# A change to a kernel

A Trainium2 kernel in raw Bass. Each change is traced through the code before it is run; then its result is given, and at the end why.

## The inputs

From the reference program:

~~~python
kernel_name = 'mk_decoder_preln_d1_seqx_r4_5ef8a4'
~~~

The reference program's inputs, by name, type and shape:

~~~text
x: float32 [16, 256, 512]
ctx_2048: float32 [16, 256, 512]
L0_attn_wq: float32 [512, 512]
L0_attn_wk: float32 [32, 512]
L0_attn_wv: float32 [32, 512]
L0_attn_wo: float32 [512, 512]
L0_attn_k_compress_w: float32 [8, 32]
L0_attn_v_compress_w: float32 [8, 32]
L0_attn_k_decompress_w: float32 [32, 8]
L0_attn_v_decompress_w: float32 [32, 8]
L0_xattn_w: float32 [512]
L0_xattn_u: float32 [512]
L0_ffn_w_gate: float32 [2048, 512]
L0_ffn_w_up: float32 [2048, 512]
L0_ffn_w_down: float32 [512, 2048]
L0_ffn_ln_weight: float32 [2048]
~~~

## The kernel

This version passes the check below.

~~~python
import numpy as np
import concourse.bass as bass
from concourse import mybir
from concourse.alu_op_type import AluOpType as ALU
fp32 = mybir.dt.float32
bf16 = mybir.dt.bfloat16
ACT = mybir.ActivationFunctionType
AX = mybir.AxisListType
B, S, D = 16, 256, 512
H, HD, MLA = 16, 32, 8
I = 2048
P = 128
NT = S // P
NC = D // P
NI = I // P
BLK = 64
QW = 3 * BLK
QE = HD + 1
QP = 3 * QE
SUM = HD + 1
ROUNDS = 2 * NC
FN = 512
NF = I // FN
MAGIC = 12582912.0
LN_EPS, RMS_EPS, QUANT_EPS, SUM_EPS = 1e-5, 1e-6, 1e-5, 1e-8
U_BOUND = 80.0
class Steps:
    def __init__(self, nc, name, engine, known, unit=1, once=False):
        self.name, self.engine, self.unit = name, engine, unit
        self.sem = nc.alloc_semaphore("s_" + name)
        self.steps, self.per_run = known.get(name, ({}, 1))
        self.base = 0 if once else unit * self.per_run
        if self.base:
            engine.sem_inc(self.sem, self.base)
        self.found, self.n, self.i, self.waited, self.most = {}, 0, 0, {}, 0
    def begin(self, i):
        self.i, self.n, self.waited = i, 0, {}
    def resume(self, i):
        self.i, self.waited = i, {}
    def done(self, instruction, label):
        self.n += 1
        self.found[label] = self.n
        self.most = max(self.most, self.n)
        instruction.then_inc(self.sem, self.unit)
    def _wait(self, other, k, back):
        rel = k - back * other.per_run
        if self.waited.get(other.name, -10**9) >= rel:
            return
        self.waited[other.name] = rel
        value = (other.i * other.per_run + rel) * other.unit + other.base
        if not isinstance(value, int) or value > other.base:
            self.engine.wait_ge(other.sem, value)
    def after(self, other, label, back=0):
        self._wait(other, other.steps.get(label, 0), back)
    def own(self):
        self._wait(self, self.n, 0)
    def earlier(self, other):
        self._wait(other, 0, 0)
    def ended(self, other, runs):
        self.engine.wait_ge(other.sem, runs * other.per_run * other.unit + other.base)
    def carry(self, spare):
        self.engine.memset(spare, 0.0)
def build(nc, a, out, scratch, kv_scratch, known):
    def sb(name, shape, dt=fp32):
        return nc.alloc_sbuf_tensor(name, shape, dt)
    ident = sb("ident", [P, P])
    ident_bf = sb("ident_bf", [P, P], bf16)
    cos_q = sb("cos_q", [P, NT, HD])
    sin_q = sb("sin_q", [P, NT, HD])
    rope_kv = sb("rope_kv", [3 * HD, S])
    blend = sb("blend", [P, NT * H * 2])
    minus_half = sb("minus_half", [P, 2])
    ln_eps = sb("ln_eps", [P, 2])
    spare = sb("spare", [P, 1])
    warm = sb("warm", [P, 1])
    wq_sb = sb("wq_sb", [P, NC, D])
    wo_sb = sb("wo_sb", [P, NC, D])
    wkv_sb = sb("wkv_sb", [P, NC, 3 * HD])
    squeeze = sb("squeeze", [3 * HD, 2 * MLA])
    grow_k = sb("grow_k", [2 * MLA, P])
    grow_v = sb("grow_v", [2 * MLA, HD])
    w_up_gate = sb("w_up_gate", [P, 2, NC, I], bf16)
    w_down = sb("w_down", [P, NI, D], bf16)
    lnw = sb("lnw", [P, I])
    wu = sb("wu", [P, 2, NC])
    wkv_s = sb("wkv_s", [P, 8, NC])
    decay_tab = sb("decay_tab", [P, NC, S])
    bonus_tab = sb("bonus_tab", [P, NC, S])
    abs_sums = sb("abs_sums", [P, 3, NC])
    abs_sum = sb("abs_sum", [P, 3])
    abs_tot = sb("abs_tot", [P, 3])
    w_mean = sb("w_mean", [P, 3])
    w_scale = sb("w_scale", [P, 3])
    ext = sb("ext", [P, 4, B])
    ext1 = sb("ext1", [P, 4])
    ext_all = sb("ext_all", [P, 4])
    grid = sb("grid", [P, 3, 2])
    wide = sb("wide", [P, 3, NC * S])
    xT, heads_T = [wide[:, k, :].rearrange("p (c s) -> p c s", c=NC) for k in (0, 1)]
    q_stack = wide[:, 1:3, :].rearrange("p k n -> p (k n)").bitcast(bf16).rearrange("p (h s) -> p h s", h=H)
    k_stack = sb("k_stack", [P, S], bf16)
    k_row = sb("k_row", [P, 2])
    k_shift = sb("k_shift", [P, 1])
    k_scale = sb("k_scale", [P, 1])
    ctx_b = sb("ctx_b", [P, NT, D])
    kv_b = sb("kv_b", [P, S + NT * HD])
    v_q = kv_b[:, S:].rearrange("p (t e) -> p t e", t=NT)
    v_win = sb("v_win", [P, NT, 3, SUM])
    prob = sb("prob", [P, 2, NT, 2, QW])
    rec = sb("rec", [P, NT * H * 2])
    tok = sb("tok", [P, NT, D])
    att_all = sb("att_all", [P, NT * H * 2 * SUM])
    att = att_all[:, :].rearrange("p (n e) -> p n e", e=SUM)
    q_rope, q_sin = [att_all[:, k * NT * H * QE:(k + 1) * NT * H * QE].rearrange("p (t h e) -> p t h e", t=NT, e=QE)
                     for k in (0, 1)]
    q_parts = [flat[:, 0:H * QP // 2].bitcast(bf16).rearrange("p (h n e) -> p h n e", h=H, n=3)
               for flat in (tok[:, :, :].rearrange("p t d -> p (t d)"),
                            prob[:, :, :, :, :].rearrange("p a b c q -> p (a b c q)"))]
    x1 = sb("x1", [P, NT, D])
    sums = sb("sums", [P, 4 * NC * S + 2 * NC * (S + 1)])
    E, Ev, G, Gv = [sums[:, k * NC * S:(k + 1) * NC * S].rearrange("p (c s) -> p c s", c=NC) for k in range(4)]
    num_state, den_state = [
        sums[:, 4 * NC * S + k * NC * (S + 1):4 * NC * S + (k + 1) * NC * (S + 1)]
        .rearrange("p (c s) -> p c s", c=NC) for k in (0, 1)]
    tok_f = sb("tok_f", [P, NT, D])
    amax = sb("amax", [P, 2, NT])
    q_tok = sb("q_tok", [P, NT, D], bf16)
    x2_new = sb("x2_new", [P, NT, D])
    x2 = sb("x2", [P, NT, D])
    qT = sb("qT", [P, NC, S], bf16)
    deq = sb("deq", [P, 2, NT])
    gated = sb("gated", [P, 2, FN])
    hid = sb("hid", [P, 2, FN])
    hid_w = sb("hid_w", [P, NT, I])
    hid_q = sb("hid_q", [P, NT, I], bf16)
    hid_T = sb("hid_T", [P, NT, NI, P], bf16)
    fs = sb("fs", [P, NT, NF + 8])
    def placed(where, at, n):
        return where[:, at:at + n]
    steps_t = x2_new[:, 0, :].rearrange("p (n s) -> p n s", n=2)
    x_in = [placed(sums, u * NT * D, NT * D).rearrange("p (t d) -> p t d", t=NT) for u in (0, 1)]
    xn_in = [placed(sums, (2 + u) * NT * D, NT * D).rearrange("p (t d) -> p t d", t=NT) for u in (0, 1)]
    xT_in = [placed(sums, (4 + u) * NC * S, NC * S).rearrange("p (c s) -> p c s", c=NC) for u in (0, 1)]
    roped_kv = [placed(att_all, u * S, S)[0:3 * HD, :] for u in (0, 1)]
    small_kv = [placed(att_all, (2 + u) * S, S)[0:2 * MLA, :] for u in (0, 1)]
    kv_raw = [placed(att_all, 4 * S + u * (S + NT * HD), S + NT * HD) for u in (0, 1)]
    stage = [hid_w[:, 0, :], hid_w[:, 1, :], hid_T[:, :, :, :].rearrange("p t c s -> p (t c s)").bitcast(fp32)]
    ln_stats = {n: (sb(f"stats_{n}", [P, NT, 6]), sb(f"mv_{n}", [P, NT, 2]), sb(f"rstd_{n}", [P, NT]))
                for n in ("u0", "u1", "att", "wkv")}
    bank = [nc.alloc_psum_tensor(f"bank{k}", [P, 512], fp32) for k in range(8)]
    bank_bf = [bank[k][:, :].bitcast(bf16) for k in range(8)]
    def in_bank(k, c):
        return bank[k][:, :].rearrange("p (c s) -> p c s", c=c)
    every = []
    def steps(name, engine, unit=1, once=False):
        every.append(Steps(nc, name, engine, known, unit, once))
        return every[-1]
    te, ve, se, ge, sy = nc.tensor, nc.vector, nc.scalar, nc.gpsimd, nc.sync
    pe_const = steps("const_pe", te)
    first_ld, ld = steps("first_loads", se, 16, True), steps("const_loads", ge, 16, True)
    wv, wa, wg = [steps("const_" + n, e, once=True) for n, e in (("dve", ve), ("act", se), ("pool", ge))]
    for dst, src in ((ident, "ident"), (rope_kv, "rope_kv"), (squeeze, "squeeze"), (grow_k, "grow_k"),
                     (grow_v, "grow_v")):
        first_ld.done(se.dma_start(dst.ap(), a[src]), src)
    first_ld.done(se.dma_start(wkv_sb[:, :, :], a["wkvT"].rearrange("(c p) n -> p c n", p=P)), "wkvT")
    for dst, src in ((ident_bf, "ident_bf"), (cos_q, "cos_q"), (sin_q, "sin_q"), (blend, "blend"),
                     (wu, "wu"), (k_row, "k_row")):
        ld.done(ge.dma_start(dst.ap(), a[src]), src)
    for dst, src in ((wq_sb, "wqT"), (wo_sb, "woT")):
        ld.done(ge.dma_start(dst[:, :, :], a[src].rearrange("(c p) n -> p c n", p=P)), src)
    ld.done(ge.dma_start(steps_t, a["steps_t"]), "steps_t")
    ld.done(ge.dma_start(lnw[:, :], a["lnw"].to_broadcast([P, I])), "lnw")
    wv.done(ve.memset(minus_half[:, :], -0.5), "half")
    wv.done(ve.memset(ln_eps[:, :], LN_EPS), "eps")
    wv.done(ve.memset(ext[:, :, :], -3.0e38), "no_ext")
    wg.after(wv, "eps")
    for e in (te, ve, se):
        e.wait_ge(first_ld.sem, first_ld.base + 16 * first_ld.per_run)
    kd = [steps(f"keys_load{u}", sy, 16) for u in (0, 1)]
    ks = [steps(f"keys_store{u}", se, 16) for u in (0, 1)]
    kr = [steps(f"keys_raw{u}", se, 16) for u in (0, 1)]
    kf, kfg = steps("keys_norm_dve", ve), steps("keys_norm_pool", ge)
    kp, kv, ka = steps("keys_pe", te), steps("keys_dve", ve), steps("keys_act", se)
    front, back_ = (*kd, kf, kfg), (*ks, *kr, kp, kv, ka)
    both = (0, 1)
    def keys_load(j):
        for s in front:
            s.begin(j)
        for u in both:
            kd[u].after(kf, f"norm{u}", back=1)
            kd[u].done(sy.dma_start(x_in[u], a["x"][j * 2 + u].rearrange("(t p) d -> p t d", p=P)), "x")
    def keys_norm():
        for u in both:
            st, mv, rs = ln_stats[f"u{u}"]
            kf.after(kd[u], "x")
            kf.after(kfg, f"rstd{u}", back=1)
            for t in range(NT):
                kf.done(ve.bn_stats(st[:, t, :], x_in[u][:, t, :]), "bn")
            kf.own()
            kf.carry(spare[:, :])
            for t in range(NT):
                kf.done(ve.bn_aggr(mv[:, t, :], st[:, t, :]), f"mv{u}")
            kfg.after(kf, f"mv{u}")
            kfg.after(kf, f"norm{u}", back=1)
            kfg.done(ge.tensor_tensor(rs[:, :], mv[:, :, 1], ln_eps[:, :], op=ALU.add), "var")
            kfg.own()
            kfg.done(ge.tensor_tensor(rs[:, :], rs[:, :], minus_half[:, :], op=ALU.pow), f"rstd{u}")
    def keys_apply():
        for u in both:
            st, mv, rs = ln_stats[f"u{u}"]
            kf.after(kfg, f"rstd{u}")
            kf.after(kp, f"xT{u}", back=0 if kp.n else 1)
            for t in range(NT):
                kf.done(ve.tensor_scalar(xn_in[u][:, t, :], x_in[u][:, t, :], mv[:, t, 0:1],
                                         rs[:, t:t + 1], ALU.subtract, ALU.mult), f"norm{u}")
    def keys_transpose(ahead):
        for u in both:
            kp.after(kf, f"norm{u}", back=ahead)
            kp.after(ka, f"xT{u}", back=1)
            for c in range(NC):
                for t in range(NT):
                    last = te.transpose(in_bank(4 * u + c // 2, 2)[:, c % 2, t * P:(t + 1) * P],
                                        xn_in[u][:, t, c * P:(c + 1) * P], ident[:, :])
                if c % 2:
                    kp.done(last, f"xT{u}" if c > 2 else f"half{u}")
        for u in both:
            ka.after(ks[u], "xT", back=1)
            ka.after(kp, f"kv{u}", back=1)
            for n, label in ((0, f"half{u}"), (1, f"xT{u}")):
                ka.after(kp, label)
                ka.done(se.copy(xT_in[u][:, 2 * n:2 * n + 2, :], in_bank(4 * u + n, 2)), label)
    def keys_project(j):
        for u in both:
            ks[u].after(ka, f"xT{u}")
            ks[u].done(se.dma_start(scratch[j * 2 + u], xT_in[u]), "xT")
            kp.after(ka, f"xT{u}")
            kp.after(kv, f"min{u}", back=1)
            for c in range(NC):
                last = te.matmul(bank[4 * u + 2][0:3 * HD, 0:S], wkv_sb[:, c, :], xT_in[u][:, c, :],
                                 start=c == 0, stop=c == NC - 1)
            kp.done(last, f"kv{u}")
        for u in both:
            kv.after(kp, f"kv{u}")
            kv.done(ve.tensor_tensor(roped_kv[u], bank[4 * u + 2][0:3 * HD, 0:S], rope_kv[:, :], op=ALU.mult),
                    f"roped{u}")
            kp.after(kv, f"roped{u}")
            kp.done(te.matmul(bank[4 * u + 3][0:2 * MLA, 0:S], squeeze[:, :], roped_kv[u], start=True, stop=True),
                    f"small{u}")
            ka.after(kp, f"small{u}")
            ka.done(se.copy(small_kv[u], bank[4 * u + 3][0:2 * MLA, 0:S]), f"small{u}")
    def keys_raw(j):
        for u in both:
            kp.after(ka, f"small{u}")
            kp.done(te.matmul(bank[4 * u + 2][:, 0:S], grow_k[:, :], small_kv[u], start=True, stop=True), f"k{u}")
            for t in range(NT):
                last = te.matmul(bank[4 * u + 3][:, t * HD:(t + 1) * HD], small_kv[u][:, t * P:(t + 1) * P],
                                 grow_v[:, :], start=t == 0, stop=True, skip_group_check=True)
            kp.done(last, f"v{u}")
        for u in both:
            b = j * 2 + u
            kv.after(kr[u], "raw", back=1)
            for n, (src, dst, rows) in enumerate(((bank[4 * u + 2][:, 0:S], kv_raw[u][:, 0:S], HD),
                                                  (bank[4 * u + 3][:, 0:NT * HD], kv_raw[u][:, S:], P))):
                kv.after(kp, "kv"[n] + f"{u}")
                kv.after(wv, "no_ext")
                kv.done(ve.tensor_copy(dst, src), f"raw{u}")
                kv.done(ve.tensor_reduce(ext[0:rows, 2 * n, bass.ds(b, 1)], src[0:rows], AX.X, ALU.max), "max")
                kv.done(ve.tensor_reduce(ext[0:rows, 2 * n + 1, bass.ds(b, 1)], src[0:rows], AX.X, ALU.min,
                                         negate=True), f"min{u}")
    def keys_store(j):
        for u in both:
            kr[u].after(kv, f"raw{u}")
            kr[u].done(se.dma_start(kv_scratch[j * 2 + u], kv_raw[u]), "raw")
    mats = [a["wgT"].rearrange("(c p) n -> c p n", p=P), a["wuT"].rearrange("(c p) n -> c p n", p=P),
            a["wdT"].rearrange("(k c p) n -> k p c n", p=P, c=NI // NC)]
    stage_as_loaded = [stage[0], stage[1], stage[2].rearrange("p (c n) -> p c n", n=D)]
    md, td = [[steps(f"{n}_loads{m}", sy, 16) for m in range(3)] for n in ("mean", "tern")]
    ma, ta, tv = steps("mean_act", se), steps("tern_act", se), steps("tern_dve", ve)
    def mean_load(m, k):
        md[m].after(ma, f"abs{m}", back=1)
        md[m].done(sy.dma_start(stage_as_loaded[m], mats[m][k]), "load")
    def mean_sum(m, k):
        ma.after(md[m], "load")
        ma.done(se.activation(stage[m], stage[m], ACT.Abs, accum_out=abs_sums[:, m, bass.ds(k, 1)]), f"abs{m}")
    def tern_load(m, k):
        td[m].after(tv, f"clip{m}", back=1)
        td[m].done(sy.dma_start(stage_as_loaded[m], mats[m][k]), "load")
    def tern_scale(m):
        ta.after(td[m], "load")
        ta.done(se.activation(stage[m], stage[m], ACT.Copy, scale=w_scale[:, m:m + 1]), f"scaled{m}")
    def tern_round(m, k):
        tv.after(ta, f"scaled{m}")
        tv.done(ve.tensor_scalar(stage[m], stage[m], MAGIC, MAGIC, ALU.add, ALU.subtract), f"round{m}")
        dst = w_up_gate[:, m, k, :] if m < 2 else \
            w_down[:, :, :].rearrange("p (k c) n -> p k (c n)", k=NC)[:, k, :]
        tv.own()
        tv.done(ve.tensor_scalar(dst, stage[m], 1.0, -1.0, ALU.min, ALU.max), f"clip{m}")
    def keys_run(j, k, second, ahead):
        for s in front:
            s.begin(j)
        for s in back_:
            s.begin(j)
        for s in (*td, ta, tv) if second else (*md, ma):
            s.begin(k)
        if ahead:
            keys_load(j + 1)
        for m in range(3):
            (tern_load if second else mean_load)(m, k)
        keys_transpose(int(ahead))
        keys_project(j)
        if ahead:
            keys_norm()
        if ahead:
            keys_apply()
        keys_raw(j)
        for m in range(3):
            if second:
                tern_scale(m)
                tern_round(m, k)
            else:
                mean_sum(m, k)
        keys_store(j)
    keys_load(0)
    keys_norm()
    keys_apply()
    with nc.Fori(0, NC) as j:
        keys_run(j, j, False, True)
    sc = {n: wkv_s[:, k, :] for k, n in enumerate(("grow", "neg_grow", "decay", "u", "h", "neg_h"))}
    for s in (wv, wa, pe_const):
        s.ended(ld, 1)
    w_, u_ = wu[:, 0, :], wu[:, 1, :]
    wv.done(ve.tensor_scalar(sc["grow"], w_, 0.0, None, ALU.max), "grow")
    wv.own()
    wv.done(ve.tensor_scalar(sc["neg_grow"], sc["grow"], -1.0, None, ALU.mult), "neg_grow")
    wv.done(ve.tensor_scalar(sc["decay"], w_, 0.0, None, ALU.min), "min")
    wv.done(ve.tensor_scalar(sc["u"], u_, U_BOUND, -U_BOUND, ALU.min, ALU.max), "u")
    wv.own()
    wv.done(ve.tensor_scalar(sc["h"], sc["u"], 0.5, None, ALU.mult), "h")
    wv.done(ve.tensor_scalar(sc["neg_h"], sc["u"], -0.5, None, ALU.mult), "neg_h")
    wv.done(ve.memset(v_win[:, :, :, :], 0.0), "v0")
    wv.own()
    wv.done(ve.memset(v_win[0:BLK, :, 0, HD:SUM], 1.0), "v1")
    wv.done(ve.memset(v_win[:, :, 1, HD:SUM], 1.0), "v2")
    wv.done(ve.memset(v_win[BLK:P, :, 2, HD:SUM], 1.0), "v3")
    wa.after(wv, "v3")
    wa.done(se.activation(sc["decay"], sc["decay"], ACT.Exp), "decay")
    for c in range(NC):
        wa.done(se.activation(decay_tab[:, c, :], steps_t[:, 0, :], ACT.Exp, scale=sc["neg_grow"][:, c:c + 1],
                              bias=sc["neg_h"][:, c:c + 1]), "decay_tab")
        wa.done(se.activation(bonus_tab[:, c, :], steps_t[:, 1, :], ACT.Exp, scale=sc["neg_grow"][:, c:c + 1],
                              bias=sc["h"][:, c:c + 1]), "bonus_tab")
    wv.ended(ma, NC)
    wv.done(ve.tensor_reduce(abs_sum[:, :], abs_sums[:, :, :], AX.X, ALU.add), "abs_sum")
    wg.after(wv, "abs_sum")
    wg.done(ge.partition_all_reduce(abs_tot[:, :], abs_sum[:, :], P, bass.bass_isa.ReduceOp.add), "abs_tot")
    wv.after(wg, "abs_tot")
    wv.done(ve.tensor_scalar(w_mean[:, :], abs_tot[:, :], 1.0 / (I * D), QUANT_EPS, ALU.mult, ALU.max), "mean")
    wv.own()
    wv.done(ve.reciprocal(w_scale[:, :], w_mean[:, :]), "w_scale")
    wa.after(wv, "w_scale")
    td[0].ended(ma, NC)
    last_run = B // 2 - 1
    with nc.Fori(NC, last_run) as j:
        keys_run(j, j - NC, True, True)
    keys_run(last_run, last_run - NC, True, False)
    gv, gg = steps("grid_dve", ve), steps("grid_pool", ge)
    gv.ended(kv, B // 2)
    gv.done(ve.tensor_reduce(ext1[:, :], ext[:, :, :], AX.X, ALU.max), "ext1")
    gg.after(gv, "ext1")
    gg.done(ge.partition_all_reduce(ext_all[:, :], ext1[:, :], P, bass.bass_isa.ReduceOp.max), "ext")
    gv.after(gg, "ext")
    both_ext = ext_all[:, :].rearrange("p (n m) -> p m n", m=2)
    gv.done(ve.tensor_tensor(grid[:, 0, :], both_ext[:, 0, :], both_ext[:, 1, :], op=ALU.add), "range")
    gv.own()
    gv.done(ve.tensor_scalar(grid[:, 0, :], grid[:, 0, :], 1.0 / 255.0, None, ALU.mult), "scale")
    gv.done(ve.tensor_scalar(grid[:, 2, :], both_ext[:, 1, :], -1.0, None, ALU.mult), "min")
    gv.own()
    gv.done(ve.reciprocal(grid[:, 1, :], grid[:, 0, :]), "inv")
    gv.done(ve.tensor_scalar(k_scale[:, :], grid[:, 0, 0:1], float(1.0 / np.sqrt(HD)), None, ALU.mult), "k_scale")
    gv.own()
    gv.done(ve.tensor_scalar(k_shift[:, :], grid[:, 2, 0:1], grid[:, 1, 0:1], 128.0, ALU.mult, ALU.add), "shift")
    gv.own()
    m_xT, m_x, m_ctx, m_kv = [steps(n, sy, 16) for n in ("load_xT", "load_x", "load_ctx", "load_kv")]
    pe, dve, act, pool = [steps("att_" + n, e) for n, e in (("pe", te), ("dve", ve), ("act", se), ("pool", ge))]
    wpe, wdve, wact, wpool = [steps("wkv_" + n, e) for n, e in (("pe", te), ("dve", ve), ("act", se), ("pool", ge))]
    fpe, fdve, fact, fpool = [steps("ffn_" + n, e) for n, e in (("pe", te), ("dve", ve), ("act", se), ("pool", ge))]
    f_out = [steps(f"store{t}", sy, 16) for t in range(NT)]
    att_steps = (m_xT, m_x, m_ctx, m_kv, pe, dve, act, pool)
    hand = steps("hand_x2", sy, 16)
    wkv_steps = (wpe, wdve, wact, wpool, hand)
    ffn_steps = (fpe, fdve, fact, fpool, *f_out)
    for s in (pe, act, pool, m_xT, dve):
        s.ended(kv, B // 2)
        s.ended(ka, B // 2)
        s.ended(kp, B // 2)
        for u in (0, 1):
            s.ended(ks[u], B // 2)
            s.ended(kr[u], B // 2)
    def table(on, function):
        on.own()
        on.done(se.activation(warm[:, :], ln_eps[:, 0:1], function), "table")
    def row_sums(on, key, src, t):
        on.done(ve.bn_stats(ln_stats[key][0][:, t, :], src[:, t, :]), "bn")
    def row_stats(on, pool_on, key):
        st, mv, rs = ln_stats[key]
        on.own()
        on.carry(spare[:, :])
        for t in range(NT):
            on.done(ve.bn_aggr(mv[:, t, :], st[:, t, :]), "mv")
        pool_on.after(on, "mv")
        pool_on.done(ge.tensor_tensor(rs[:, :], mv[:, :, 1], ln_eps[:, :], op=ALU.add), "var")
        pool_on.own()
        pool_on.done(ge.tensor_tensor(rs[:, :], rs[:, :], minus_half[:, :], op=ALU.pow), "rstd")
    def normalise(on, pool_on, key, src, dst, label):
        st, mv, rs = ln_stats[key]
        on.after(pool_on, "rstd")
        for t in range(NT):
            on.done(ve.tensor_scalar(dst[:, t, :], src[:, t, :], mv[:, t, 0:1], rs[:, t:t + 1],
                                     ALU.subtract, ALU.mult), label)
    def att_loads(b):
        m_xT.after(pe, "q1", back=1)
        m_xT.done(sy.dma_start(xT, scratch[b]), "xT")
        m_kv.after(pe, f"pv{ROUNDS - 1}", back=1)
        m_kv.done(sy.dma_start(kv_b[:, :], kv_scratch[b]), "kv")
        m_ctx.after(pe, "ctxT", back=1)
        m_ctx.done(sy.dma_start(ctx_b[:, :, :], a["ctx"][b].rearrange("(t p) d -> p t d", p=P)), "ctx")
    def att_load_x(b):
        m_x.after(wdve, "x2_1")
        m_x.done(sy.dma_start(x1[:, :, :], a["x"][b].rearrange("(t p) d -> p t d", p=P)), "x")
    def att_queries(t):
        pe.after(m_xT, "xT")
        pe.after(act, "exp1", back=1)
        for c in range(NC):
            last = te.matmul(bank[2 + t][:, :], xT[:, c, t * P:(t + 1) * P], wq_sb[:, c, :],
                             start=c == 0, stop=c == NC - 1)
        pe.done(last, f"q{t}")
    def att_grid():
        dve.after(m_kv, "kv")
        dve.after(pe, f"pv{ROUNDS - 1}", back=1)
        parts = ((0, kv_b[:, 0:S]), (1, kv_b[:, S:]))
        for n, x in parts:
            dve.done(ve.tensor_scalar(x, x, grid[:, 2, n:n + 1], grid[:, 1, n:n + 1],
                                      ALU.subtract, ALU.mult), "steps")
        dve.own()
        dve.done(ve.tensor_scalar(kv_b[:, :], kv_b[:, :], MAGIC, MAGIC, ALU.add, ALU.subtract), "round")
        dve.own()
        dve.done(ve.tensor_scalar(kv_b[:, :], kv_b[:, :], 0.0, 255.0, ALU.max, ALU.min), "clip")
        dve.own()
        dve.done(ve.tensor_scalar(k_stack[0:QP, :], kv_b[0:QP, 0:S], k_row[0:QP, 0:1], k_row[0:QP, 1:2],
                                  ALU.mult, ALU.add), "k")
        for part, lo, hi in ((0, 0, BLK), (1, 0, P), (2, BLK, P)):
            dve.done(ve.tensor_scalar(v_win[lo:hi, :, part, 0:HD], v_q[lo:hi, :, :], grid[lo:hi, 0, 1:2],
                                      grid[lo:hi, 2, 1:2], ALU.mult, ALU.add), "v")
    def att_rope(t):
        half = HD // 2
        dve.after(pe, f"q{t}")
        dve.after(pe, "kT", back=1)
        q = bank[2 + t][:, :].rearrange("p (h e) -> p h e", e=HD)
        rope, rest = q_rope[:, t, :, 0:HD], q_sin[:, t]
        dve.done(ve.tensor_tensor(rope, q, cos_q[:, t:t + 1, :].to_broadcast([P, H, HD]), op=ALU.mult), "cos")
        for lo, hi in ((0, half), (half, HD)):
            dve.done(ve.tensor_tensor(
                rest[:, :, lo:hi], q[:, :, half - lo:half - lo + half],
                sin_q[:, t:t + 1, lo:hi].to_broadcast([P, H, half]), op=ALU.mult), f"sin{t}")
        dve.own()
        dve.done(ve.tensor_tensor(rope, rope, rest[:, :, 0:HD], op=ALU.add), "rope")
    def att_parts(t):
        rope, rest = q_rope[:, t, :, 0:HD], q_sin[:, t]
        dve.own()
        total = q_rope[:, t, :, HD]
        dve.done(ve.tensor_reduce(total, rope, AX.X, ALU.add), "total")
        dve.own()
        dve.done(ve.tensor_scalar(total, total, k_shift[:, :], None, ALU.mult), "total")
        dve.own()
        parts = [q_parts[t][:, :, n, :] for n in range(3)]
        dve.done(ve.tensor_copy(parts[0], q_rope[:, t]), "high")
        dve.own()
        dve.done(ve.tensor_tensor(rest, q_rope[:, t], parts[0], op=ALU.subtract), "rest")
        dve.own()
        dve.done(ve.tensor_copy(parts[1], rest), "middle")
        dve.own()
        dve.done(ve.tensor_tensor(parts[2], rest, parts[1], op=ALU.subtract), f"parts{t}")
    def att_queries_T(t):
        pe.after(dve, "Ev", back=1)
        pe.after(dve, f"parts{t}")
        act.after(pe, "wo1", back=1)
        for k in (0, 1):
            for n in range(H // 2):
                last = te.transpose(bank_bf[2 * t + k][0:QP, n * P:(n + 1) * P],
                                    q_parts[t][:, k * H // 2 + n].rearrange("p n e -> p (n e)"), ident_bf[:, :])
            pe.done(last, f"partsT{t}{k}")
            act.after(pe, f"partsT{t}{k}")
            act.done(se.copy(q_stack[0:QP, k * H // 2:(k + 1) * H // 2, t * P:(t + 1) * P],
                             bank_bf[2 * t + k][0:QP, :].rearrange("p (h s) -> p h s", s=P)), f"stack{t}")
    def scores(r):
        gp, i = divmod(r, NC)
        head = 2 * gp * NC + i
        for kt in range(NT):
            if r >= 2:
                pe.after(act, f"prob{r - 2}{kt}")
            else:
                pe.after(act, "stack1")
                pe.after(dve, "v")
            q = q_stack[0:QP, head:head + NC + 1:NC, kt * BLK:kt * BLK + QW]
            s = bank[2 * (r % 2) + kt][:, 0:2 * QW].rearrange("p (g q) -> p g q", g=2)
            pe.done(te.matmul(s, k_stack[0:QP, kt * P:(kt + 1) * P], q, start=True, stop=True), f"s{r}{kt}")
            if r >= 2:
                act.after(pe, f"pv{r - 2}")
            else:
                act.after(pe, f"pv{ROUNDS - 2 + r}", back=1)
            act.after(pe, f"s{r}{kt}")
            act.done(se.activation(prob[:, r % 2, kt, :, :], s, ACT.Sigmoid, scale=k_scale[:, :]),
                     f"prob{r}{kt}")
    def window_sums(r):
        gp, i = divmod(r, NC)
        pe.after(act, f"att{r - 1}") if r else pe.after(wact, "qT", back=1)
        pe.after(act, f"prob{r}1")
        o = bank[7][:, 0:NT * 2 * 2 * SUM].rearrange("p (t g s) -> p t g s", t=NT, g=2)
        first = True
        for g in range(2):
            pa, pb = prob[:, r % 2, 0, g, :], prob[:, r % 2, 1, g, :]
            for lo, hi, t, p, q0, key_tile, parts, c0 in (
                    (0, P, 0, pa, 0, 0, (1, 3), 0),
                    (BLK, P, 0, pb, 0, 1, (0, 1), SUM),
                    (0, BLK, 1, pb, BLK, 1, (0, 2), 0),
                    (0, BLK, 1, pa, P, 0, (2, 3), 0),
                    (BLK, P, 1, pb, P, 1, (1, 3), 0)):
                last = te.matmul(
                    o[lo:hi, t, g, c0:c0 + SUM * (parts[1] - parts[0])], p[:, q0:q0 + hi - lo],
                    v_win[:, key_tile, parts[0]:parts[1], :].rearrange("p a e -> p (a e)"),
                    start=first, stop=True, skip_group_check=True)
                first = False
        pe.done(last, f"pv{r}")
        act.after(pe, f"pv{r}")
        hs = att[:, :, :].rearrange("p (t h s) e -> p t h (s e)", t=NT, h=H)
        for t in range(NT):
            act.done(se.copy(hs[:, t, 2 * gp * NC + i:(2 * gp + 1) * NC + i + 1:NC, :], o[:, t]), f"att{r}")
    def att_blend():
        dve.after(act, f"att{ROUNDS - 1}")
        row = att[:, :, HD]
        dve.done(ve.tensor_scalar(rec[:, :], row, SUM_EPS, None, ALU.add), "eps")
        dve.own()
        dve.done(ve.reciprocal(rec[:, :], rec[:, :]), "rec")
        dve.own()
        dve.done(ve.tensor_tensor(rec[:, :], rec[:, :], blend[:, :], op=ALU.mult), "weigh")
        dve.own()
        dve.done(ve.tensor_tensor(att[:, :, 0:HD], att[:, :, 0:HD],
                                  rec[:, :].unsqueeze(2).to_broadcast([P, NT * H * 2, HD]), op=ALU.mult), "win")
        dve.own()
        two = att[:, :, 0:HD].rearrange("p (n s) e -> p n s e", s=2)
        dve.after(pe, "kT", back=1)
        dve.done(ve.tensor_tensor(tok[:, :, :].rearrange("p t (h e) -> p (t h) e", e=HD), two[:, :, 0, :],
                                  two[:, :, 1, :], op=ALU.add), "att")
    def att_heads_T():
        pe.after(dve, "att")
        pe.after(fact, "hT11")
        for t in range(NT):
            for c in range(NC):
                last = te.transpose(in_bank(t, NC)[:, c, :], tok[:, t, c * P:(c + 1) * P], ident[:, :])
            pe.done(last, f"attT{t}")
            act.after(pe, f"attT{t}")
            act.done(se.copy(heads_T[:, :, t * P:(t + 1) * P], in_bank(t, NC)), f"attT{t}")
    def att_out():
        for t in range(NT):
            pe.after(act, f"attT{t}")
            for c in range(NC):
                last = te.matmul(bank[2 + t][:, :], heads_T[:, c, t * P:(t + 1) * P], wo_sb[:, c, :],
                                 start=c == 0, stop=c == NC - 1)
            pe.done(last, f"wo{t}")
        dve.after(m_x, "x")
        for t in range(NT):
            dve.after(pe, f"wo{t}")
            dve.done(ve.tensor_tensor(x1[:, t, :], bank[2 + t][:, :], x1[:, t, :], op=ALU.add), "x1")
            dve.own()
            row_sums(dve, "att", x1, t)
    def att_norm():
        row_stats(dve, pool, "att")
        dve.after(pe, "attT1")
        normalise(dve, pool, "att", x1, tok, "k_norm")
    def transposed(src, k0, label):
        for c in range(NC):
            for t in range(NT):
                last = te.transpose(in_bank(k0 + c // 2, 2)[:, c % 2, t * P:(t + 1) * P],
                                    src[:, t, c * P:(c + 1) * P], ident[:, :])
        pe.done(last, label)
    def att_context():
        pe.after(m_ctx, "ctx")
        transposed(ctx_b, 0, "ctxT")
    def att_exp():
        pe.after(dve, "k_norm")
        transposed(tok, 2, "kT")
        act.after(pe, "kT")
        act.after(wpool, "y")
        for k in (0, 1):
            act.done(se.activation(E[:, 2 * k:2 * k + 2, :], in_bank(2 + k, 2), ACT.Exp), f"exp{k}")
        dve.after(pe, "ctxT")
        dve.after(wpe, "yT1")
        for k in (0, 1):
            dve.after(act, f"exp{k}")
            dve.done(ve.tensor_tensor(Ev[:, 2 * k:2 * k + 2, :], in_bank(k, 2), E[:, 2 * k:2 * k + 2, :],
                                      op=ALU.mult), "Ev")
    def wkv_weights(k):
        label, dst, src, by = (("G", G, E, decay_tab), ("Gv", Gv, Ev, decay_tab), ("F", E, E, bonus_tab),
                               ("Fv", Ev, Ev, bonus_tab))[k]
        wpool.after(dve, "Ev", back=1)
        wpool.after(wdve, "state", back=1)
        if k == 2:
            wpool.own()
        wpool.done(ge.tensor_tensor(dst[:, :, :], src[:, :, :], by[:, :, :], op=ALU.mult), label)
    def wkv_scan():
        wdve.own()
        for state in (den_state, num_state):
            wdve.done(ve.memset(state[:, :, 0:1], 0.0), "zero")
        for state, src, label in ((den_state, G, "G"), (num_state, Gv, "Gv")):
            wdve.after(wpool, label)
            for c in range(NC):
                wdve.done(ve.tensor_tensor_scan(state[:, c, 1:S + 1],
                                                sc["decay"][:, c:c + 1].to_broadcast([P, S]), src[:, c, :],
                                                0.0, ALU.mult, ALU.add), "state")
    def wkv_add():
        wdve.own()
        wdve.after(wpool, "Fv")
        wdve.done(ve.tensor_tensor(E[:, :, :], E[:, :, :], den_state[:, :, 0:S], op=ALU.add), "den")
        wpool.after(wdve, "state")
        wpool.own()
        wpool.done(ge.tensor_tensor(Ev[:, :, :], Ev[:, :, :], num_state[:, :, 0:S], op=ALU.add), "num")
    def wkv_divide(c0):
        cs = slice(c0, c0 + NC // 2)
        wdve.own()
        wdve.done(ve.reciprocal(E[:, cs, :], E[:, cs, :]), f"inv{c0}")
        wpool.after(wdve, f"inv{c0}")
        wpool.own()
        wpool.done(ge.tensor_tensor(Ev[:, cs, :], Ev[:, cs, :], E[:, cs, :], op=ALU.mult), "y")
    def wkv_residual(t):
        k = 6 - t
        wpe.after(wpool, "y")
        wpe.after(*((fact, "hT01") if t else (fact, f"silu1{NF - 1}")))
        for c in range(NC):
            last = te.transpose(in_bank(k, NC)[:, c, :], Ev[:, c, t * P:(t + 1) * P], ident[:, :])
        wpe.done(last, f"yT{t}")
        wdve.after(wpe, f"yT{t}")
        wdve.after(dve, "x1", back=1)
        wdve.after(hand, "x2", back=1)
        wdve.done(ve.tensor_tensor(x2_new[:, t, :], bank[k][:, :], x1[:, t, :], op=ALU.add), f"x2_{t}")
    def wkv_norm():
        wdve.own()
        for t in range(NT):
            row_sums(wdve, "wkv", x2_new, t)
        row_stats(wdve, wpool, "wkv")
    def wkv_quantise():
        wdve.after(wpe, "qT", back=1)
        normalise(wdve, wpool, "wkv", x2_new, tok_f, "f_norm")
        wdve.own()
        am, inv = amax[:, 0, :], amax[:, 1, :]
        wdve.done(ve.tensor_reduce(am, tok_f[:, :, :], AX.X, ALU.max, apply_absolute_value=True), "amax")
        wdve.own()
        wdve.done(ve.tensor_scalar(am, am, QUANT_EPS, None, ALU.max), "clip")
        wdve.own()
        wdve.done(ve.reciprocal(inv, am), "inv")
        wdve.after(fdve, f"qscale{NT - 1}")
        wdve.after(fact, f"silu{NT - 1}{NF - 1}")
        for n in range(2):
            wdve.done(ve.tensor_scalar(deq[:, n, :], am, w_mean[:, n:n + 1], 1.0 / 127.0, ALU.mult, ALU.mult), "deq")
        wdve.own()
        wdve.done(ve.tensor_scalar(inv, inv, 127.0, None, ALU.mult), "scale")
        wdve.own()
        for t in range(NT):
            wdve.done(ve.tensor_scalar(tok_f[:, t, :], tok_f[:, t, :], inv[:, t:t + 1], None, ALU.mult), "scaled")
        wdve.own()
        for t in range(NT):
            wdve.done(ve.tensor_scalar(q_tok[:, t, :], tok_f[:, t, :], MAGIC, MAGIC, ALU.add, ALU.subtract), "q")
    def wkv_q_T(att_on):
        wpe.after(wdve, "q")
        if att_on:
            wpe.after(act, f"att{ROUNDS - 1}")
        both_t = bank_bf[7].rearrange("p (c s) -> p c s", c=NC)
        for t in range(NT):
            for c in range(NC):
                last = te.transpose(both_t[:, c, t * P:(t + 1) * P], q_tok[:, t, c * P:(c + 1) * P], ident_bf[:, :])
        wpe.done(last, "qT")
        wact.after(wpe, "qT")
        wact.after(fpe, f"u{NT - 1}{NF - 1}")
        wact.done(se.copy(qT[:, :, :], both_t), "qT")
    def wkv_hand_over():
        for t in range(NT):
            hand.after(f_out[t], "y")
        hand.after(wdve, "x2_1")
        hand.done(sy.dma_start(x2[:, :, :], x2_new[:, :, :]), "x2")
    def ffn_bank(k):
        if k >= 3:
            t, n = divmod((k - 3) // 2, NF)
            fpe.after(*((fdve, f"h{t}{n}") if (k - 3) % 2 else (fact, f"silu{t}{n}")))
        else:
            fpe.after(*((fdve, "out0"), (fact, "hT01"), (fdve, "out1"))[k], back=1)
        return 4 + k % 3
    def ffn_squares(t, n):
        fact.after(fdve, f"h{t}{n}")
        fact.done(se.activation(gated[:, n % 2, :], hid[:, n % 2, :], ACT.Square,
                                accum_out=fs[:, t, n:n + 1]), f"sq{t}{n}")
    def ffn_up(t, chunks, lag):
        def before(n):
            return (f"{t}{n - 2}", 0) if n >= 2 else (f"{1 - t}{n + 2}", 1 - t)
        for n in chunks:
            cols = slice(n * FN, (n + 1) * FN)
            used_by, back = before(n)
            fpe.after(wact, "qT", back=lag)
            used = []
            for m in (0, 1):
                used.append(ffn_bank(2 * (NF * t + n) + m))
                for c in range(NC):
                    last = te.matmul(bank[used[m]][:, :], qT[:, c, t * P:(t + 1) * P], w_up_gate[:, m, c, cols],
                                     start=c == 0, stop=c == NC - 1)
                fpe.done(last, f"{'gu'[m]}{t}{n}")
            gb, ub = used
            fact.after(fpe, f"g{t}{n}")
            fact.after(fact, f"sq{used_by}", back=back)
            fact.after(wdve, "deq", back=lag)
            fact.done(se.activation(gated[:, n % 2, :], bank[gb][:, :], ACT.Silu, scale=deq[:, 0, t:t + 1]),
                      f"silu{t}{n}")
            if n != chunks[0]:
                ffn_squares(t, n - 1)
            fdve.after(fpe, f"u{t}{n}")
            fdve.after(fact, f"silu{t}{n}")
            fdve.after(fact, f"sq{used_by}", back=back)
            fdve.after(fpool, f"z{used_by}", back=back)
            fdve.done(ve.tensor_tensor(hid[:, n % 2, :], bank[ub][:, :], gated[:, n % 2, :], op=ALU.mult),
                      f"h{t}{n}")
            fpool.after(fdve, f"h{t}{n}")
            fpool.after(fdve, f"q{t}", back=1)
            fpool.done(ge.tensor_tensor(hid_w[:, t, cols], hid[:, n % 2, :], lnw[:, cols], op=ALU.mult),
                       f"z{t}{n}")
    ffn_col = [{n: fs[:, t, NF + k:NF + k + 1] for k, n in enumerate(
        ("am", "ms", "rstd", "norm", "top", "inv", "qscale", "deq"))} for t in range(NT)]
    def ffn_peak(t):
        col, up = ffn_col[t], deq[:, 1, t:t + 1]
        fdve.after(fact, f"sq{t}{NF - 1}")
        fdve.done(ve.tensor_reduce(col["ms"], fs[:, t, 0:NF], AX.X, ALU.add), "ss")
        fdve.own()
        fdve.done(ve.tensor_scalar(col["ms"], col["ms"], up, up, ALU.mult, ALU.mult), "ms")
        fdve.own()
        fdve.done(ve.tensor_scalar(col["ms"], col["ms"], 1.0 / I, RMS_EPS, ALU.mult, ALU.add), f"ms{t}")
        fpool.after(fdve, f"ms{t}")
        fpool.done(ge.tensor_tensor(col["rstd"], col["ms"], minus_half[:, 0:1], op=ALU.pow), f"rstd{t}")
        fdve.after(fpool, f"z{t}{NF - 1}")
        fdve.done(ve.tensor_reduce(col["am"], hid_w[:, t, :], AX.X, ALU.max, apply_absolute_value=True), "am")
    def ffn_norm(t):
        col = ffn_col[t]
        fdve.own()
        fdve.after(fpool, f"rstd{t}")
        fdve.done(ve.tensor_scalar(col["norm"], col["rstd"], deq[:, 1, t:t + 1], None, ALU.mult), "norm")
        fdve.own()
        fdve.done(ve.tensor_scalar(col["top"], col["am"], col["norm"], QUANT_EPS, ALU.mult, ALU.max), "top")
        fdve.own()
        fdve.done(ve.reciprocal(col["inv"], col["top"]), "inv")
        fdve.done(ve.tensor_scalar(col["deq"], col["top"], w_mean[:, 2:3], 1.0 / 127.0, ALU.mult, ALU.mult), "deq")
        fdve.own()
        fdve.done(ve.tensor_scalar(col["inv"], col["inv"], 127.0, None, ALU.mult), "inv127")
        fdve.own()
        fdve.done(ve.tensor_scalar(col["qscale"], col["inv"], col["norm"], None, ALU.mult), f"qscale{t}")
    def ffn_quantise(t):
        fdve.own()
        fdve.done(ve.tensor_scalar(hid_w[:, t, :], hid_w[:, t, :], ffn_col[t]["qscale"], None, ALU.mult), "scaled")
        fdve.own()
        fdve.after(fpe, "hT11", back=1)
        fdve.done(ve.tensor_scalar(hid_q[:, t, :], hid_w[:, t, :], MAGIC, MAGIC, ALU.add, ALU.subtract), f"q{t}")
    def ffn_hidden_T(t, att_on):
        half = NI // 2
        if t == 0:
            fpe.after(fdve, f"h1{NF - 1}")
        elif att_on:
            fpe.after(act, f"prob{ROUNDS - 2}1")
        fpe.after(fdve, f"q{t}")
        for k in range(2):
            b = (4 if t == 0 else 0) + k
            for c in range(half):
                src = hid_q[:, t, (k * half + c) * P:(k * half + c + 1) * P]
                last = te.transpose(bank_bf[b][:, c * P:(c + 1) * P], src, ident_bf[:, :])
            fpe.done(last, f"hT{t}{k}")
            fact.after(fpe, f"hT{t}{k}")
            fact.after(fpe, f"down{t}", back=1)
            fact.done(se.copy(hid_T[:, t, k * half:(k + 1) * half, :],
                              bank_bf[b].rearrange("p (c s) -> p c s", c=half)), f"hT{t}{k}")
    def ffn_down(t, wkv_on):
        half = NI // 2
        if t and wkv_on:
            fpe.after(wdve, "x2_0")
        for c in range(NI):
            fpe.after(fact, f"hT{t}{c // half}")
            last = te.matmul(bank[(4, 6)[t]][:, :], hid_T[:, t, c, :], w_down[:, c, :],
                             start=c == 0, stop=c == NI - 1)
        fpe.done(last, f"down{t}")
    def ffn_out(b, t):
        fdve.after(fpe, f"down{t}")
        fdve.after(hand, "x2", back=1)
        fdve.done(ve.scalar_tensor_tensor(x2[:, t, :], bank[(4, 6)[t]][:, :], ffn_col[t]["deq"], x2[:, t, :],
                                          op0=ALU.mult, op1=ALU.add), f"out{t}")
        f_out[t].after(fdve, f"out{t}")
        f_out[t].done(sy.dma_start(out[b].rearrange("(t p) d -> t p d", p=P)[t], x2[:, t, :]), "y")
    def run(i, att_on=True, wkv_on=True, ffn_on=True, ahead_on=True):
        for s in att_steps:
            s.begin(i)
        for s in wkv_steps:
            s.begin(i - 1)
        for s in ffn_steps:
            s.resume(i - 2)
        def part(on, f, *args):
            if on:
                f(*args)
        def sums(r):
            part(att_on, window_sums, r)
            if r + 2 < ROUNDS:
                part(att_on, scores, r + 2)
        part(att_on, att_loads, i)
        part(att_on, att_grid)
        part(att_on, att_queries, 0)
        part(wkv_on, wkv_weights, 0)
        part(att_on, att_rope, 0)
        part(ffn_on, ffn_up, 0, (3,), 1)
        part(att_on, att_parts, 0)
        part(wkv_on, wkv_weights, 1)
        part(att_on, att_queries, 1)
        part(att_on, att_rope, 1)
        part(ffn_on, ffn_squares, 0, 3)
        part(ffn_on, ffn_up, 1, (0,), 1)
        part(wkv_on, wkv_weights, 2)
        part(att_on, att_parts, 1)
        part(ffn_on, ffn_squares, 1, 0)
        part(ffn_on, ffn_up, 1, (1,), 1)
        part(wkv_on, wkv_weights, 3)
        part(ffn_on, ffn_peak, 0)
        part(att_on, att_queries_T, 0)
        part(ffn_on, ffn_squares, 1, 1)
        part(ffn_on, ffn_up, 1, (2,), 1)
        part(att_on, att_queries_T, 1)
        part(ffn_on, ffn_norm, 0)
        part(ffn_on, ffn_up, 1, (3,), 1)
        if att_on:
            table(act, ACT.Sigmoid)
        part(att_on, scores, 0)
        part(att_on, scores, 1)
        part(ffn_on, ffn_squares, 1, 2)
        part(ffn_on, ffn_squares, 1, 3)
        part(ffn_on, ffn_quantise, 0)
        sums(0)
        part(wkv_on, wkv_scan)
        part(wkv_on, wkv_add)
        sums(1)
        part(ffn_on, ffn_hidden_T, 0, att_on)
        part(wkv_on, wkv_divide, 0)
        sums(2)
        part(wkv_on, wkv_divide, NC // 2)
        part(ffn_on, ffn_down, 0, wkv_on)
        sums(3)
        part(ffn_on, ffn_peak, 1)
        part(ffn_on, ffn_out, i - 2, 0)
        sums(4)
        part(wkv_on, wkv_residual, 0)
        part(ffn_on, ffn_norm, 1)
        sums(5)
        part(wkv_on, wkv_residual, 1)
        part(att_on, att_load_x, i)
        part(ffn_on, ffn_quantise, 1)
        part(wkv_on, wkv_norm)
        sums(6)
        sums(7)
        part(att_on, att_blend)
        part(ffn_on, ffn_hidden_T, 1, att_on)
        part(ffn_on, ffn_down, 1, wkv_on)
        part(att_on, att_heads_T)
        part(wkv_on, wkv_quantise)
        part(ffn_on, ffn_out, i - 2, 1)
        part(wkv_on, wkv_hand_over)
        part(att_on, att_out)
        part(wkv_on, wkv_q_T, att_on)
        if ahead_on:
            for s in ffn_steps:
                s.begin(i - 1)
            table(fact, ACT.Silu)
        part(att_on, att_context)
        part(att_on, att_norm)
        part(ahead_on, ffn_up, 0, (0, 1), 0)
        if att_on:
            table(act, ACT.Exp)
        part(att_on, att_exp)
        part(ahead_on, ffn_squares, 0, 1)
        part(ahead_on, ffn_up, 0, (2,), 0)
        part(ahead_on, ffn_squares, 0, 2)
    run(0, wkv_on=False, ffn_on=False, ahead_on=False)
    for s in (fpe, fdve, fact, fpool):
        s.ended(tv, NC)
    run(1, ffn_on=False)
    with nc.Fori(2, B) as i:
        run(i)
    run(B, att_on=False)
    run(B + 1, att_on=False, wkv_on=False, ahead_on=False)
    for t in range(NT):
        f_out[t].ended(f_out[t], B)
    return {s.name: (s.found, max(s.most, 1)) for s in every}
def tables():
    inv_freq = (1.0 / 10000.0 ** (np.arange(0, HD, 2, dtype=np.float32) / HD)).astype(np.float32)
    freqs = np.outer(np.arange(S, dtype=np.float32), inv_freq).astype(np.float32)
    emb = np.concatenate([freqs, freqs], -1)
    cos, sin = np.cos(emb), np.sin(emb)
    signed = np.concatenate([-sin[:, :HD // 2], sin[:, HD // 2:]], -1)
    alpha = np.linspace(0.0, 1.0, BLK, dtype=np.float32)
    block = np.concatenate([np.zeros(BLK, np.float32), alpha, alpha, alpha])
    blend = np.stack([1 - block, block], -1).reshape(NT, P, 1, 2).repeat(H, 2)
    t = np.arange(S, dtype=np.float32)
    return {
        "ident": np.eye(P, dtype=np.float32),
        "ident_bf": np.eye(P).astype(mybir.dt.np(bf16)),
        "cos_q": cos.reshape(NT, P, HD).transpose(1, 0, 2),
        "sin_q": signed.reshape(NT, P, HD).transpose(1, 0, 2),
        "rope_kv": np.concatenate([cos.T, signed.T, np.ones((HD, S), np.float32)]),
        "blend": blend.transpose(1, 0, 2, 3).reshape(P, NT * H * 2),
        "k_row": np.array([(0, 1) if p % QE == HD else (1, -128) for p in range(P)], np.float32),
        "steps_t": np.stack([t, np.maximum(t - 1, 0)])[None].repeat(P, 0),
    }
def kernel(**inputs):
    import concourse.bacc as bacc
    from concourse.bass_utils import run_bass_kernel_spmd
    g = {k: np.asarray(v) for k, v in inputs.items()}
    wk, kc, vc = g["L0_attn_wk"], g["L0_attn_k_compress_w"], g["L0_attn_v_compress_w"]
    kd, vd = g["L0_attn_k_decompress_w"], g["L0_attn_v_decompress_w"]
    half = HD // 2
    squeeze = np.zeros((3 * HD, 2 * MLA), np.float32)
    squeeze[0:HD, 0:MLA] = kc.T
    squeeze[HD:2 * HD, 0:MLA] = kc.T
    squeeze[2 * HD:, MLA:] = vc.T
    grow_k = np.zeros((2 * MLA, P), np.float32)
    grow_v = np.zeros((2 * MLA, HD), np.float32)
    for n in range(3):
        grow_k[0:MLA, n * QE:n * QE + HD] = kd.T
    grow_v[MLA:, :] = vd.T
    arrays = {
        **tables(),
        "x": g["x"], "ctx": g["ctx_2048"],
        "wqT": g["L0_attn_wq"].T, "woT": g["L0_attn_wo"].T,
        "wkvT": np.concatenate([wk, wk[half:], wk[:half], g["L0_attn_wv"]]).T,
        "squeeze": squeeze, "grow_k": grow_k, "grow_v": grow_v,
        "wu": np.stack([g["L0_xattn_w"].reshape(NC, P).T, g["L0_xattn_u"].reshape(NC, P).T], 1),
        "wgT": g["L0_ffn_w_gate"].T, "wuT": g["L0_ffn_w_up"].T, "wdT": g["L0_ffn_w_down"].T,
        "lnw": g["L0_ffn_ln_weight"].reshape(1, I),
    }
    arrays = {f"in_{k}": np.ascontiguousarray(v) for k, v in arrays.items()}
    known = {}
    for _ in range(2):
        nc = bacc.Bacc("TRN2", target_bir_lowering=False, num_devices=1)
        a = {k[3:]: nc.dram_tensor(k, v.shape, mybir.dt.from_np(v.dtype), kind="ExternalInput").ap()
             for k, v in arrays.items()}
        out = nc.dram_tensor("out", (B, S, D), fp32, kind="ExternalOutput").ap()
        scratch = nc.dram_tensor("x_norm_T", (B, P, NC, S), fp32).ap()
        kv_scratch = nc.dram_tensor("k_v_raw", (B, P, S + NT * HD), fp32).ap()
        known = build(nc, a, out, scratch, kv_scratch, known)
    r = run_bass_kernel_spmd(nc, [arrays], core_ids=[0])
    return r.results[0]["out"]
~~~

## The check

Each version is built for the chip and then run in the instruction-level simulator with its race detector on. The run must end, and the outputs must be finite and agree with the reference within bounds. A version can fail by a data race, a semaphore race, a deadlock, NaN or inf, wrong values, a read of memory that it has not written, or a refusal by the build. The simulator fills memory that was never written with NaN and refuses most reads of bytes that still belong to an earlier tile.

## Change 1, to the kernel above

~~~diff
--- before.py
+++ after.py
@@ -480,18 +480,22 @@
         dve.done(ve.tensor_copy(parts[1], rest), "middle")
         dve.own()
         dve.done(ve.tensor_tensor(parts[2], rest, parts[1], op=ALU.subtract), f"parts{t}")
-    def att_queries_T(t):
-        pe.after(dve, "Ev", back=1)
+    def att_stack(t, k):
+        act.after(pe, f"partsT{t}{k}")
+        act.after(pe, "wo1", back=1)
+        act.done(se.copy(q_stack[0:QP, k * H // 2:(k + 1) * H // 2, t * P:(t + 1) * P],
+                         bank_bf[2 * t + k][0:QP, :].rearrange("p (h s) -> p h s", s=P)), f"stack{t}{k}")
+    def att_queries_T(t, wkv_on):
+        if wkv_on:
+            pe.after(wdve, "Ev")
         pe.after(dve, f"parts{t}")
-        act.after(pe, "wo1", back=1)
         for k in (0, 1):
             for n in range(H // 2):
                 last = te.transpose(bank_bf[2 * t + k][0:QP, n * P:(n + 1) * P],
                                     q_parts[t][:, k * H // 2 + n].rearrange("p n e -> p (n e)"), ident_bf[:, :])
             pe.done(last, f"partsT{t}{k}")
-            act.after(pe, f"partsT{t}{k}")
-            act.done(se.copy(q_stack[0:QP, k * H // 2:(k + 1) * H // 2, t * P:(t + 1) * P],
-                             bank_bf[2 * t + k][0:QP, :].rearrange("p (h s) -> p h s", s=P)), f"stack{t}")
+            if t == 0:
+                att_stack(t, k)
     def scores(r):
         gp, i = divmod(r, NC)
         head = 2 * gp * NC + i
@@ -499,8 +503,9 @@
             if r >= 2:
                 pe.after(act, f"prob{r - 2}{kt}")
             else:
-                pe.after(act, "stack1")
                 pe.after(dve, "v")
+            for t in range(NT):
+                pe.after(act, f"stack{t}{gp}")
             q = q_stack[0:QP, head:head + NC + 1:NC, kt * BLK:kt * BLK + QW]
             s = bank[2 * (r % 2) + kt][:, 0:2 * QW].rearrange("p (g q) -> p g q", g=2)
             pe.done(te.matmul(s, k_stack[0:QP, kt * P:(kt + 1) * P], q, start=True, stop=True), f"s{r}{kt}")
@@ -593,16 +598,17 @@
         act.after(wpool, "y")
         for k in (0, 1):
             act.done(se.activation(E[:, 2 * k:2 * k + 2, :], in_bank(2 + k, 2), ACT.Exp), f"exp{k}")
-        dve.after(pe, "ctxT")
-        dve.after(wpe, "yT1")
+    def wkv_value():
+        wdve.after(pe, "ctxT", back=1)
+        wdve.after(wpe, "yT1", back=1)
         for k in (0, 1):
-            dve.after(act, f"exp{k}")
-            dve.done(ve.tensor_tensor(Ev[:, 2 * k:2 * k + 2, :], in_bank(k, 2), E[:, 2 * k:2 * k + 2, :],
-                                      op=ALU.mult), "Ev")
+            wdve.after(act, f"exp{k}", back=1)
+            wdve.done(ve.tensor_tensor(Ev[:, 2 * k:2 * k + 2, :], in_bank(k, 2), E[:, 2 * k:2 * k + 2, :],
+                                       op=ALU.mult), "Ev")
     def wkv_weights(k):
         label, dst, src, by = (("G", G, E, decay_tab), ("Gv", Gv, Ev, decay_tab), ("F", E, E, bonus_tab),
                                ("Fv", Ev, Ev, bonus_tab))[k]
-        wpool.after(dve, "Ev", back=1)
+        wpool.after(wdve, "Ev")
         wpool.after(wdve, "state", back=1)
         if k == 2:
             wpool.own()
@@ -812,6 +818,9 @@
                 part(att_on, scores, r + 2)
         part(att_on, att_loads, i)
         part(att_on, att_grid)
+        part(wkv_on, wkv_value)
+        part(ffn_on, ffn_up, 0, (2,), 1)
+        part(ffn_on, ffn_squares, 0, 2)
         part(att_on, att_queries, 0)
         part(wkv_on, wkv_weights, 0)
         part(att_on, att_rope, 0)
@@ -828,12 +837,14 @@
         part(ffn_on, ffn_up, 1, (1,), 1)
         part(wkv_on, wkv_weights, 3)
         part(ffn_on, ffn_peak, 0)
-        part(att_on, att_queries_T, 0)
+        part(att_on, att_queries_T, 0, wkv_on)
         part(ffn_on, ffn_squares, 1, 1)
         part(ffn_on, ffn_up, 1, (2,), 1)
-        part(att_on, att_queries_T, 1)
+        part(att_on, att_queries_T, 1, wkv_on)
+        part(att_on, att_stack, 1, 0)
         part(ffn_on, ffn_norm, 0)
         part(ffn_on, ffn_up, 1, (3,), 1)
+        part(att_on, att_stack, 1, 1)
         if att_on:
             table(act, ACT.Sigmoid)
         part(att_on, scores, 0)
@@ -883,8 +894,6 @@
             table(act, ACT.Exp)
         part(att_on, att_exp)
         part(ahead_on, ffn_squares, 0, 1)
-        part(ahead_on, ffn_up, 0, (2,), 0)
-        part(ahead_on, ffn_squares, 0, 2)
     run(0, wkv_on=False, ffn_on=False, ahead_on=False)
     for s in (fpe, fdve, fact, fpool):
         s.ended(tv, NC)
~~~

### Trace

1. The diff, in order.
 - `att_queries_T`: the ACT copies move into `att_stack(t, k)`, labelled `stack{t}{k}`. The PSUM banks are 2t+k and the destination is `q_stack`. PE's wait `pe.after(dve, "Ev", back=1)` becomes `pe.after(wdve, "Ev")`, only if `wkv_on`.
 - `scores`: `stack1` is replaced by `stack{t}{gp}` for both t.
 - `att_exp`/`wkv_value`: the Ev product (banks 0, 1 times `E`) moves to `wdve`, one run later, with back=1 waits.
 - `wkv_weights`: waits `wdve` "Ev" instead of `dve` "Ev" back=1.
 - `run`: `wkv_value`, `ffn_up(0,(2,),1)` and `ffn_squares(0,2)` move to the start of the next run. `att_stack(1,0)` comes before `ffn_norm`, `att_stack(1,1)` after `ffn_up(1,(3,))`.

2. Does `wkv_value` wait for the right run? In run i, `wdve.i` = i-1, `pe.i` = `act.i` = i and `wpe.i` = i-1. So "ctxT" back=1 and `exp{k}` back=1 name run i-1, and `wpe` "yT1" back=1 names index i-2, which ran in run i-1. In run 1, `yT1` has a value at or below base, so no wait is emitted, and nothing earlier read `Ev`. The operands are one PSUM and one SBUF input on VectorE, which is legal. This closes.

3. Are banks 0 and 1 held until the later Ev product? After "ctxT" in run i-1, PE in run i writes banks 2 and 3 (`att_queries`, after `exp1` back=1), then banks 4 to 6 for the FFN. Banks 0 and 1 are written next by `att_queries_T(0)`, which waits `wdve` "Ev" of index i-1. Run 0 has no earlier Ev product. In run B, with `att_on` false, the next writer is `ffn_hidden_T(1)`. Before it on PE, `wkv_residual` waits `wpool` "y", which follows G, which waits "Ev". Closed by those waits.

4. `wpool.after(wdve, "Ev")` has rel 2. The following `wpool.after(wdve, "state", back=1)` has a rel of at most 0 and is dropped by the cache, which is sound since the counter of one engine has then passed the whole earlier run. `E` is rewritten by exp only after `wpool` "y" of that run, and `F` rewrites `E` on the same pool queue after "Ev". Closes.

5. The moved FFN chunk: does the step numbering hold? `resume` keeps n, so the order 00, 01, sq00, sq01, then 02, sq02, 03 in the next run keeps every label's relative place. With lag 1, `wact` "qT" and `wdve` "deq" name index i-2, the FFN's own batch, and `qT`/`deq` are rewritten later in run i behind `u13` and `silu13`. `ffn_bank(4)` is bank 4+1=5 after `h00`; `ffn_bank(5)` is bank 6 after `silu01`. `gated` and `hid` slot 0 wait `sq00` and `z00`. Closes.

6. Heads read by `scores`. `head = 2*gp*NC + i`, and the slice takes head and head+4. For r=0..3, gp=0, heads 0..7 are read, copied by k=0. For r=4..7, gp=1, heads 8..15 are read, copied by k=1. As a question of who writes `q_stack` before the read, `stack{t}{gp}` for t=0,1 is exactly right. `q_stack`'s overlap with `heads_T` closes too, because `partsT` of run i lies after `wo1` of run i-1 on the same counter.

7. The other role of the old wait: it released the PSUM banks. `att_queries_T(1)` fills bank 2 (k=0) and bank 3 (k=1). `att_stack(1,0)` reads bank 2 and `att_stack(1,1)` reads bank 3: `bank_bf[2 * t + k][0:QP, :]`. `scores` writes `bank[2 * (r % 2) + kt][:, 0:2 * QW]`:
 - r=0: kt=0 writes bank 0, kt=1 writes bank 1.
 - r=1: kt=0 writes bank 2, kt=1 writes bank 3.
 - r=2 onward: PE waits `prob{r-2}{kt}`, which is after all stacks on ACT.

8. Does r=0 have cover for bank 1? Bank 1 is read by `stack01`. r=0 has gp=0 and waits `stack00` and `stack10`. ACT issues `stack00`, `stack01`, later `stack10`, with one counter, so reaching `stack10` includes `stack01`. Closed.

9. Does r=1, kt=1 have cover for bank 3? The waits named are `pe.after(dve, "v")`, `pe.after(act, "stack00")` and `pe.after(act, "stack10")`, all already satisfied and cached after r=0, so none is emitted. Bank 3's reader is `stack11`, issued on ACT later than `stack10`, so the count for `stack10` says nothing about it. The old text waited `stack1`, whose recorded step was the last copy, k=1.

10. Could another PE wait before `s11` imply `stack11`? Between `partsT11` and `s11`, PE runs `ffn_up(1,(3,))` and `s00`, `s01`, `s10`. `ffn_up(1,(3,))` has k=14 and 15: `ffn_bank` waits `fdve h11` and `fact silu12`, both issued before `stack11`. The cached `wact` "qT" back=1 adds nothing. `scores(0)` waits only those in step 9. ACT's `prob00` comes after `stack11`, but PE does not wait on it before `s11`. No line closes the gap.

11. Run 0 already has it. With `ffn_on` and `wkv_on` false, ACT queues `stack10`, `stack11`, table, `prob00`; PE, released at `stack10`, issues `s00`, `s01`, `s10`, then `s11` writes bank 3, partitions 0..127, columns 0..383 while `stack11` reads partitions 0..98 of that bank. Steady runs are wider open: `stack11` also stands behind `silu13` and `sq12` on ACT. The Trainium skill's PSUM page states that TensorE writing and ScalarE reading one bank × quadrant at once is a collision the hardware does not arbitrate, so a semaphore must order them.

12. Remaining places: the `warm` writes keep their order (the two-chunk `ffn_up` still makes ACT wait on `h00`, behind the Silu warm-up), and no wait names a later event than its own queue can supply, so no cycle shows. Deleted label `dve` "Ev" has no remaining user.

13. Weighing: the only open place is bank 3 between `stack11` on ACT and `s11` on PE. It is unordered on every run from run 0, and damaged values would only follow from it. The forecast is that the race detector reports a data race on PSUM bank 3.

Verdict before the run: it fails with a data race (chance of passing: 4 in 100).

### Result

The version failed with a data race.

~~~text
PsumBankConflict: PSUM bank conflict (core 0): PE WRITE(bank3) and the earlier Activation READ(bank3) both use PSUM bank 3, partitions 0-31, and nothing orders them: the earlier instruction is Activation instruction #123 and engine PE is only synchronized with Activation instructions through #122.
Prior Instruction I-1297 : ACT TensorCopy wait:S[s_att_pe]>=42 out=[dt.bfloat16@wide_set+4224:[[6144, 99], [256, 8], [1, 128]]] in=[dt.bfloat16@bank3_set:[[1024, 99], [1, 1024]]]  update:S[s_att_act]++1
Current Instruction I-1311 :  PE Matmult out=[dt.float32@bank3_set:[[512, 128], [1, 384]]] in=[dt.bfloat16@wide_set+2368:[[6144, 99], [1024, 2], [1, 192]], dt.bfloat16@k_stack_set+128:[[256, 99], [1, 128]]] start_tensor_calc=True stop_tensor_calc=True tile_size=(128, 128) tile_position=(0, 0)  update:S[s_att_pe]++1
~~~

## Trying a fix

Step 9 found this fault. PE instruction I-1311 is `s11`, writing bank3; Activation instruction #123, I-1297, is `stack11`, reading bank3. PE is synchronized only through #122, `stack10`. The repair must make `s11` wait for `stack11`; rounds 0 and 1 can name the drained bank.

~~~diff
--- before.py
+++ after.py
@@ -505,4 +505,5 @@
             else:
                 pe.after(dve, "v")
+                pe.after(act, f"stack{r}{kt}")
             for t in range(NT):
                 pe.after(act, f"stack{t}{gp}")
~~~

Score `s{r}{kt}` writes bank 2r+kt, exactly the bank that `stack{r}{kt}` reads, so all four first writes are now covered. The head waits stay. A cycle is the new risk: ACT reaches `stack11` behind `silu13` and `sq12`, but their PE producers precede `scores` in the queue, and the DVE step `h12` needs nothing from the scores. The label exists and its count exceeds the cached one. A fault hidden in the moved Ev product or FFN chunk remains possible. Chance of passing: 90 in 100.

The patched version passed the check.

The pass confirms that the wait for `stack{r}{kt}` orders `s11` behind `stack11` in the simulator; the patched version was not run on a chip. It cures the fault. Only `s11` gains a wait, so `s10` may still run before `stack11`, and nothing of the change is given up. The forecast's "behind `silu13` and `sq12`" is false: `ffn_up(1, (3,))` issues no square, so `silu13` and `sq11` precede `stack11`.

## Why change 1 failed

The old `pe.after(act, "stack1")` named the last of the t=1 copies, so one wait covered both the data in `q_stack` and the ACT reads of banks 2 and 3. The rule that decides the case is in the message and on the Trainium skill's PSUM page: two engines on one bank and quadrant must be ordered. That page says that colliding reads mostly return wrong data, so results on a chip can be wrong whenever the two overlap.

The trace in hindsight. The finding was right: steps 7, 9 and 10 found bank 3, `stack11` and `s11`. Step 11 is false in one clause: `stack11` "also stands behind `silu13` and `sq12`". `ffn_up(1, (3,))` has a single chunk, so it calls no `ffn_squares`, and `part(ffn_on, ffn_squares, 1, 2)` comes after both opening scores; ahead of `stack11` are `silu13` and `sq11`. The finding does not need it. Step 3 also has an order wrong: in run i the moved `ffn_up(0, (2,))` writes banks 5 and 6 before `att_queries` writes bank 2, not after; banks 0 and 1 are untouched either way, so its closing stands. No second fault showed, and the patched version's pass supports, in the simulator, the closings in steps 2 to 6, 8 and 12.

To carry over. When one completion label is split into finer ones, list everything the old wait protected, both the data read and the PSUM banks released for overwriting, and check each new wait against both.
